# A change to a kernel

A Trainium2 kernel in raw Bass. Each change is traced through the code before it is run; then its result is given, and at the end why.

## The inputs

From the reference program:

~~~python
kernel_name = 'mk_seq_preln_d1_jaxref_r8_9670b2'
~~~

The reference program's inputs, by name, type and shape:

~~~text
L0_attn_x: float32 [16, 256, 128]
L0_attn_Wq: float32 [128, 128]
L0_attn_Wk: float32 [128, 128]
L0_attn_Wv: float32 [128, 128]
L0_attn_Wo: float32 [128, 128]
L0_ffn_Wqkv: float32 [6, 128, 3072]
L0_ffn_q_scale: float32 [6, 64]
L0_ffn_k_scale: float32 [6, 64]
L0_ffn_Wo: float32 [6, 1024, 128]
L0_ffn_ln_g: float32 [6, 128]
L0_ffn_ln_b: float32 [6, 128]
L0_ffn_W1: float32 [6, 128, 682]
L0_ffn_b1: float32 [6, 682]
L0_ffn_W2: float32 [6, 341, 128]
L0_ffn_b2: float32 [6, 128]
~~~

## The kernel

This version passes the check below. Parts that the changes do not touch are left out, as marked.

~~~python
from contextlib import ExitStack
import math
import concourse.bass as bass
from concourse import mybir
F32 = mybir.dt.float32
BF16 = mybir.dt.bfloat16
ALU = mybir.AluOpType
ACT = mybir.ActivationFunctionType
AX = mybir.AxisListType
P = 128
SEQS, SEQ, DIM = 16, 256, 128
TILES = SEQ // P
HA, DA = 16, 8
DEPTH, HEADS, DH = 6, 16, 64
INNER = HEADS * DH
# ... lines 16 to 27 left out
TABLE_SET = "natural_log_exp_and_others"
def need(eng, sem, value):
    if isinstance(value, int) and value <= 0:
        return
    eng.wait_ge(sem, value)
def need_apart(eng, idle, sem, value):
    need(eng, sem, value)
    eng.sem_inc(idle, 1)
def build(nc, x_in, wq_t, wk_t, wv_t, wo_t, wqkv, q_scale, k_scale, wo2, ln_g, ln_b, w1, b1, w2, b2,
          c_ident, c_winmask, c_causal, c_headmask, c_rot, out):
    with ExitStack() as ctx:
        def sb(name, shape, dt=F32):
            return ctx.enter_context(nc.sbuf_tensor(name, shape, dt))
# ... lines 41 to 43 left out
        xres = sb("xres", [P, SEQS * TILES, DIM])
        x1 = sb("x1", [P, SEQS * TILES, DIM])
# ... lines 46 to 53 left out
        Wqkv = sb("Wqkv", [P, 3 * INNER])
# ... lines 55 to 65 left out
        AQ = [area1[:, 2, :], sb("AQb", [P, 2048])[:, :]]
# ... lines 67 to 85 left out
        xn = sb("xn", [P, TILES, DIM])
        xnT = sb("xnT", [P, SEQ])
        G = sb("G", [P, NF, SEQ])
# ... lines 89 to 95 stand in the diff
        lw = sb("lw", [P, 6, TILES])
        statsb = sb("statsb", [P, TILES, 6])
# ... lines 98 to 112 left out
        V = [a.rearrange("p (t n) -> p t n", t=TILES) for a in (area2[:, 2048:4096], area5[:, :])]
# ... lines 114 to 117 left out
        names = ("d_x d_x2 d_wa d_wap d_rot d_c d_wq d_wk d_wv d_qks d_wo d_ln d_ff d_out i_const i_zero i_pad i_dve i_pool i_sp i_guess i_pe d_id d_wav d_hm "
                 "a_lnc a_lnr a_lnn a_xh a_xt a_xe a_qk a_qe a_ke a_km a_v a_ve a_s a_mx a_e a_t a_te "
                 "a_pv a_oe a_rc a_mu a_td i_slot a_on a_wo a_x1 b_lnc b_lnr b_lnn "
# ... lines 121 to 127 stand in the diff
         a_pv, a_oe, a_rc, a_mu, a_td, i_slot, a_on, a_wo, a_x1, b_lnc, b_lnr, b_lnn,
# ... lines 129 to 135 stand in the diff
        TR = [ps[:, 6, :], ps[:, 7, :]]
        N_CONST = 2
# ... lines 138 to 168 left out
            return (P0k[:, k, :, 0:P], P0k[:, k, :, P:SEQ], P1k[:, k, :, :])[int(b[1])]
        def block_seen(b):
# ... lines 171 to 185 stand in the diff
            return len(order) * n + order.index(x) + 1
        def upto(n):
            return min(n, UNITS - 1) if isinstance(n, int) else n
        def stack_steps(eng, step, lags):
# ... lines 190 to 201 left out
        def layer_of(u, lag, layer):
            return layer - 1 if isinstance(u, int) and u < lag else layer
        def place(h):
            return (h % 2) * PAIRS + h // 2
        def unit(u, back):
            if isinstance(u, int):
                k = (u - back) % SEQS * TILES
                return slice(k, k + TILES)
            return bass.ds((u - back) * TILES, TILES)
        @block.sync
        def _(sp):
# ... lines 213 to 266 left out
            def step(n, u, par, live, layer):
                now, one, two, three = live
                first = isinstance(u, int) and u == 0 and 0 < layer < DEPTH
# ... lines 270 to 292 left out
        def _(pool):
# ... lines 294 to 329 left out
            def make_sines(l):
# ... lines 331 to 333 left out
                for j in range(2):
                    sc = qks[:, j, :].unsqueeze(1).broadcast_to([P, TILES, DH])
                    pool.tensor_tensor(tab[:, :, j, 0:h], rot[:, :, 2 * j + 1, 0:h], sc[:, :, h:DH],
                                       ALU.mult).then_inc(s_tab, 1)
                    pool.tensor_tensor(tab[:, :, j, h:DH], rot[:, :, 2 * j + 1, h:DH], sc[:, :, 0:h],
                                       ALU.mult).then_inc(s_tab, 1)
                pool.wait_ge(s_tab, 6 * l + 6)
            def stage_x(n, u):
                need(pool, s_xt, n)
                need_apart(pool, i_pool, s_x, n + 1)
                pool.tensor_copy(xst[:, :, :], xres[:, unit(u, 0), :]).then_inc(s_st, 1)
            def keep_x2(n, u, last):
# ... lines 346 to 355 stand in the diff
                q4 = QH[:, col].rearrange("p (h d) -> p h d", d=DH)
# ... lines 357 to 363 stand in the diff
                T = 2 * n + t
                col = slice(j * INNER, (j + 1) * INNER)
# ... lines 366 to 378 stand in the diff
                p3 = Pr[:, t, :].rearrange("p (h k) -> p h k", h=HEADS)
                pool.tensor_tensor(p3, p3, lsum[:, 1, :].unsqueeze(2).broadcast_to([P, HEADS, 2 * WIN]),
                                   ALU.mult).then_inc(s_pn, 1)
            def step(n, u, par, live, layer):
                now, one, two, three = live
# ... lines 384 to 421 stand in the diff
                act.activation(w[:, 1, :], m[:, :, 1], ACT.Ln, bias=eps_c).then_inc(lsem, 1)
                need(act, lsem, 2 * n + 1)
                act.activation(w[:, 2, :], w[:, 1, :], ACT.Exp, bias=guess_c, scale=-0.5).then_inc(lsem, 1)
# ... lines 425 to 449 left out
            def a_step(n, par, head, mid, tail):
# ... lines 451 to 463 left out
                if mid:
                    need(act, a_t, NBLK * (n - 1))
                    if isinstance(n, int) and n == 1:
# ... lines 467 to 473 stand in the diff
                    a_evac(n - 1, "02")
# ... lines 475 to 490 left out
            def x_evac(n, par):
# ... lines 492 to 494 left out
                act.activation(xsT[h:DIM, par, 1:SEQ + 1], home("x")[h:DIM, 0:SEQ], ACT.Copy).then_inc(s_xe, 1)
            def exps(n, t):
                need(act, s_sub, 4 * n + 2 * t + 2)
                act.activation(Pr[:, t, :], Pr[:, t, :], ACT.Exp).then_inc(s_exp, 1)
            def gelus(n, c):
                m = FCH[c][1]
                need(act, s_h, 3 * n + c + 1)
                act.activation(G[0:m, c, :], home(f"h{c}")[0:m, SEQ:2 * SEQ], ACT.Gelu,
                               bias=b1s[0:m, 1, c:c + 1]).then_inc(s_gl, 1)
# ... lines 504 to 516 stand in the diff
            def squares(n, t, j):
                col = slice(j * INNER, (j + 1) * INNER)
                need(act, (s_hq, s_hk)[j], 4 * n + 2 * t + 2)
                act.activation(SQ[:, col], QH[:, col], ACT.Square).then_inc((s_sqq, s_sqk)[j], 1)
            def norm_guess(n, t):
                T = 2 * n + t
                need(act, s_fl, T + 1)
                act.activation(ss[:, 2, :], ss[:, 1, :], ACT.Ln).then_inc(s_lg, 1)
                need(act, s_lg, T + 1)
                act.activation(ss[:, 3 + t, :], ss[:, 2, :], ACT.Exp, bias=guess_c, scale=-0.5).then_inc(s_iv, 1)
            def v_evac(n, part, par):
                t, h = int(part[0]), int(part[1])
                need(act, s_pv, nth(n, PARTS["V"], part))
                act.activation(V[par][:, t, 512 * h:512 * h + 512], home("V" + part), ACT.Copy).then_inc(s_ve, 1)
            def turn_evac(n, x):
# ... lines 532 to 534 left out
                if x[0] == "k":
                    at = slice(WIN + P * t, WIN + P * t + P)
                    act.activation(kT[:, 4 * g:4 * g + 4, at], tr, ACT.Copy).then_inc(s_te, 1)
                else:
                    if x == "q10":
# ... lines 540 to 552 stand in the diff
                need(act, s_o, 2 * n + g + 1)
                c = 4 * g + 2 * b
                act.activation(oT[:, c:c + 2, :], ps[:, VALUE_HOME[g][b], :].rearrange("p (c n) -> p c n", c=2),
                               ACT.Copy).then_inc(s_oe, 1)
            def xn_evac(n, layer):
                need(act, s_xn, n + 1)
                act.wait_ge(d_ln, 32 * (layer + 1))
# ... lines 560 to 643 stand in the diff
            def moments(n, chain, src, st, m):
# ... lines 645 to 647 left out
                need_apart(dve, i_dve, chain, 2 * n + 1)
# ... lines 649 to 651 left out
            def newton(n, rsem, nsem, m, w):
                need(dve, rsem, 2 * n + 2)
                z, sq, y = w[:, 2, :], w[:, 3, :], w[:, 4, :]
                dve.tensor_tensor(sq, z, z, ALU.mult).then_inc(nsem, 1)
# ... lines 656 to 703 left out
            def a_step(n, par, head, mid, tail):
# ... lines 705 to 742 left out
                if isinstance(n, int) and n == 0:
                    dve.wait_ge(d_x2, 16)
            attention_steps(dve, a_step)
            a_gather(SEQS - 1)
# ... lines 747 to 758 stand in the diff
            def soft_sum(n, t):
                T = 2 * n + t
                need(dve, s_exp, T + 1)
                dve.tensor_reduce(lsum[:, 0, :], Pr[:, t, :].rearrange("p (h k) -> p h k", h=HEADS), AX.X, ALU.add).then_inc(s_sum, 1)
                need(dve, s_sum, T + 1)
                need(dve, s_pn, T)
                dve.reciprocal(lsum[:, 1, :], lsum[:, 0, :]).then_inc(s_rl, 1)
            def turn(n, t):
                T = 2 * n + t
                need(dve, s_pn, T + 1)
                dve.transpose(PTr[t][:, :, :, :].rearrange("p b h i -> p h b i"), Pr[:, t, :]).then_inc(s_T, 1)
            def gated(n, c):
                m = FCH[c][1]
                need(dve, s_gl, 3 * n + c + 1)
                dve.scalar_tensor_tensor(H[0:m, c, :], home(f"h{c}")[0:m, 0:SEQ], b1s[0:m, 0, c:c + 1],
                                         G[0:m, c, :], ALU.add, ALU.mult).then_inc(s_g, 1)
            def sum_q(n, t):
                T = 2 * n + t
                need(dve, s_sqq, T + 1)
                dve.tensor_reduce(ss[:, 0, 0:HEADS], SQ[:, 0:INNER].rearrange("p (h d) -> p h d", d=DH), AX.X, ALU.add).then_inc(s_rq, 1)
            def sum_k(n, t):
                T = 2 * n + t
                need(dve, s_sqk, T + 1)
                dve.tensor_reduce(ss[:, 0, HEADS:], SQ[:, INNER:].rearrange("p (h d) -> p h d", d=DH), AX.X, ALU.add).then_inc(s_rk, 1)
            def floor_norms(n, t):
                T = 2 * n + t
                need(dve, s_rq, T + 1)
                need(dve, s_rk, T + 1)
                dve.tensor_scalar(ss[:, 1, :], ss[:, 0, :], NORM_FLOOR * NORM_FLOOR, None, ALU.max, ALU.max,
                                  accum_out=junk[:, :]).then_inc(s_fl, 1)
                dve.tensor_scalar(small[:, t, 0, :], ss[:, 0, :], NORM_FLOOR * NORM_FLOOR, None, ALU.max).then_inc(s_nw, 1)
# ... lines 790 to 796 stand in the diff
                dve.wait_ge(s_nw, 4 * T + 2)
                dve.tensor_tensor(w, w, z, ALU.mult).then_inc(s_nw, 1)
                dve.wait_ge(s_nw, 4 * T + 3)
                dve.scalar_tensor_tensor(y, w, NEWTON, z, ALU.subtract, ALU.mult, reverse0=True).then_inc(s_nw, 1)
            def load_cosines(l):
                dve.wait_ge(s_tab, 6 * l + 2)
                dve.tensor_copy(cosp, ctab[:, :, :, :]).then_inc(s_ct, 1)
                dve.wait_ge(s_ct, l + 1)
# ... lines 805 to 829 stand in the diff
            def shifted(t):
                return x2s[:, t, 0:3:2, :]
            def x2_moments(n):
# ... lines 833 to 836 left out
                last.then_inc(s_lnc, 1)
# ... lines 838 to 852 left out
            def layer_norm(n):
                y = lnp[:, 1, :]
                dve.wait_ge(s_lnn, 4 * n + 4)
                for t in range(TILES):
                    last = dve.scalar_tensor_tensor(xn[:, t, :].rearrange("p (a e) -> p a e", a=2), shifted(t), mv[:, t, 0:1],
# ... lines 858 to 860 left out
            def step(n, u, par, live, layer):
                now, one, two, three = live
                begin = isinstance(n, int) and n == 0
                if now:
                    if isinstance(u, int) and u == 0:
                        load_cosines(layer)
                    if begin:
# ... lines 868 to 928 stand in the diff
            def a_turn(n, mid):
# ... lines 930 to 984 left out
            def a_output(n):
# ... lines 986 to 992 left out
            def a_step(n, par, head, mid, tail):
                old = 1 - par
# ... lines 995 to 1067 left out
                    a_scores(n, 6, par)
            pe.wait_ge(d_id, 16)
# ... lines 1070 to 1096 stand in the diff
                              W1[:, half * FF + f0:half * FF + f0 + m], xnT[:, :], start=True, stop=True)
                last.then_inc(s_h, 1)
            def project(n, kind, part, par):
                t, h = int(part[0]), int(part[1])
                at, done = (("Q", s_pq), ("K", s_pk), ("V", s_pv))[("Q", "K", "V").index(kind)]
                w0 = ("Q", "K", "V").index(kind) * INNER + 512 * h
                mm(home(kind + part), xsT[:, par, t * P:(t + 1) * P], Wqkv[:, w0:w0 + 512],
                   start=True, stop=True).then_inc(done, 1)
# ... lines 1105 to 1125 left out
            def turn(n, x):
                j, t, g = "qk".index(x[0]), int(x[1]), int(x[2])
                for c in range(4):
                    at = j * INNER + g * 512 + c * P
                    last = tp(home(x)[:, c * P:(c + 1) * P], AQ[t][:, at:at + P], ident[:, :])
# ... lines 1131 to 1138 stand in the diff
                        for k in range(2):
                            half = slice(DH * k, DH * k + DH)
                            last = mm(ps[32 * w:32 * w + 32, SCORE_HOME[k], 2 * WIN * c:2 * WIN * (c + 1)],
                                      qT[half, c, 32 * w:32 * w + 32], kT[half, c, k0:k0 + 2 * WIN],
                                      start=False, stop=True, skip_group_check=True)
# ... lines 1144 to 1150 stand in the diff
                        last = mm(home("y")[:, t * P:(t + 1) * P], H[0:k, c, t * P:(t + 1) * P], W2[0:k, c, :],
                                  start=(c == 0), stop=(c == NF - 1))
                last.then_inc(s_y, 1)
            def step(n, u, par, live, layer):
                now, one, two, three = live
                old = 1 - par
                static = isinstance(u, int)
                first = static and u == 0
                begin = isinstance(n, int) and n == 0
                loaded = 16 * (layer + 1)
                if begin:
                    pe.wait_ge(a_oe, SEQS)
# ... lines 1163 to 1278 stand in the diff
    f = np.float32
# ... lines 1280 to 1290 left out
    half = np.arange(0, DH, 2, dtype=f)
# ... lines 1292 to 1324 left out
~~~

## The check

Each version is built for the chip and then run in the instruction-level simulator with its race detector on. The run must end, and the outputs must be finite and agree with the reference within bounds. A version can fail by a data race, a semaphore race, a deadlock, NaN or inf, wrong values, a read of memory that it has not written, or a refusal by the build. The simulator fills memory that was never written with NaN and refuses most reads of bytes that still belong to an earlier tile.

## Change 1, to the kernel above

~~~diff
--- before.py
+++ after.py
@@ -89,7 +89,6 @@
         H = sb("H", [P, NF, SEQ])
         ss = sb("ss", [P, 5, 2 * HEADS])
         mx = sb("mx", [P, HEADS])
-        inv0 = sb("inv0", [P, 2 * HEADS])
         lsum = sb("lsum", [P, 2, HEADS])
         stats = sb("stats", [P, TILES, 6])
         mv = sb("mv", [P, TILES, 2])
@@ -121,7 +120,7 @@
                  "s_x s_st s_xt s_xe s_pq s_pk s_pv s_sqq s_sqk s_rq s_rk s_fl s_lg s_iv s_nw s_hq s_hk "
                  "s_aq s_ak s_bq s_bk s_rot s_tr s_te s_mk s_sc s_mx s_sub s_exp s_sum s_rl s_pn s_T "
                  "s_o s_oe s_ve s_wo s_r1 d_sh s_lnc s_lnr s_lnn s_ln s_xn s_xne s_h s_gl s_g s_y s_xc "
-                 "s_tab s_ct s_nq s_nk s_n0 s_half d_bd0 d_bd1")
+                 "s_tab s_ct s_nq s_nk s_n0 s_half d_wv1 d_bd0 d_bd1")
         S = {n: sem(n) for n in names.split()}
         (d_x, d_x2, d_wa, d_wap, d_rot, d_c, d_wq, d_wk, d_wv, d_qks, d_wo, d_ln, d_ff, d_out, i_const, i_zero, i_pad, i_dve, i_pool, i_sp, i_guess, i_pe, d_id, d_wav, d_hm,
          a_lnc, a_lnr, a_lnn, a_xh, a_xt, a_xe, a_qk, a_qe, a_ke, a_km, a_v, a_ve, a_s, a_mx, a_e, a_t, a_te,
@@ -129,7 +128,7 @@
          s_x, s_st, s_xt, s_xe, s_pq, s_pk, s_pv, s_sqq, s_sqk, s_rq, s_rk, s_fl, s_lg, s_iv, s_nw, s_hq, s_hk,
          s_aq, s_ak, s_bq, s_bk, s_rot, s_tr, s_te, s_mk, s_sc, s_mx, s_sub, s_exp, s_sum, s_rl, s_pn, s_T,
          s_o, s_oe, s_ve, s_wo, s_r1, d_sh, s_lnc, s_lnr, s_lnn, s_ln, s_xn, s_xne, s_h, s_gl, s_g, s_y, s_xc,
-         s_tab, s_ct, s_nq, s_nk, s_n0, s_half, d_bd0, d_bd1) = [S[n] for n in names.split()]
+         s_tab, s_ct, s_nq, s_nk, s_n0, s_half, d_wv1, d_bd0, d_bd1) = [S[n] for n in names.split()]
         cosp = ps[:, 2, 0:SEQ].rearrange("p (t j d) -> p t j d", t=TILES, j=2)
         small = ps[:, 2, SEQ:SEQ + 192].rearrange("p (t a h) -> p t a h", t=TILES, a=3)
         lnp = ps[:, 2, 448:452].rearrange("p (a t) -> p a t", t=TILES)
@@ -171,15 +170,17 @@
             return TURN[b].rearrange("p (h q) -> p h q", h=4)
         UNITS = DEPTH * SEQS
         STATIC = 4
-        HOME = {"x": 1, "xn": 1, "h0": 4, "h1": 0, "h2": 7, "y": 4, "out": 7,
-                "Q00": 0, "Q01": 1, "Q10": 0, "Q11": 4, "K00": 6, "K01": 5, "K10": 0, "K11": 7,
-                "V00": 4, "V01": 3, "V10": 1, "V11": 7,
-                "q00": 5, "q01": 4, "q10": 4, "q11": 4, "k00": 1, "k01": 4, "k10": 0, "k11": 5}
-        SCORE_HOME = (6, 3)
-        VALUE_HOME = ((3, 7), (5, 0))
-        PARTS = {"Q": ("01", "00", "10", "11"), "K": ("01", "00", "11", "10"), "V": ("10", "00", "11", "01")}
-        TURNS = ("q00", "q01", "k00", "k01", "q10", "q11", "k10", "k11")
-        EVICTED = ("q01", "q00", "k00", "k01", "q10", "k10", "k11", "q11")
+        HOME = {"x": 1, "xn": 7, "h0": 7, "h1": 0, "h2": 3, "y": 3, "out": 6,
+                "Q00": 0, "Q01": 1, "Q10": 7, "Q11": 4, "K00": 3, "K01": 0, "K10": 6, "K11": 4,
+                "V00": 5, "V01": 0, "V10": 7, "V11": 6,
+                "q00": 6, "q01": 6, "q10": 6, "q11": 6, "k00": 0, "k01": 7, "k10": 1, "k11": 1}
+        SCORE_HOME = (5, 4)
+        VALUE_HOME = ((7, 0), (7, 1))
+        PARTS = {"Q": ("00", "01", "10", "11"), "K": ("00", "01", "11", "10"), "V": ("00", "10", "11", "01")}
+        TURNS = ("k01", "q01", "k00", "q00", "k10", "q10", "k11", "q11")
+        EVICTED = ("k01", "q01", "k00", "q00", "q10", "k10", "k11", "q11")
+        MASKED = ("01", "00", "10", "11")
+        SUBTRACTED = ("01", "00", "11", "10")
         def home(x):
             return ps[:, HOME[x], :]
         def nth(n, order, x):
@@ -346,10 +347,10 @@
                 need_apart(pool, i_pool, s_r1, n + 1)
                 x2 = x2s[:, :, 0:2, :].rearrange("p t a e -> p t (a e)")
                 if last:
-                    whole = x1[:, unit(u, 2), :]
+                    whole = x1[:, unit(u, 3), :]
                     pool.tensor_tensor(whole, whole, x2, ALU.add).then_inc(s_xc, 1)
                 else:
-                    pool.tensor_copy(xres[:, unit(u, 2), :], x2).then_inc(s_xc, 1)
+                    pool.tensor_copy(xres[:, unit(u, 3), :], x2).then_inc(s_xc, 1)
             def sines(n, t, j):
                 col = slice(j * INNER, (j + 1) * INNER)
                 h = DH // 2
@@ -357,7 +358,7 @@
                 b4 = BQ[:, col].rearrange("p (h d) -> p h d", d=DH)
                 s4 = tab[:, t, j, :].unsqueeze(1).broadcast_to([P, HEADS, DH])
                 need(pool, (s_hq, s_hk)[j], 4 * n + 2 * t + 2)
-                need(pool, s_rot, 4 * n + 1 + j if t else 4 * n - 1 + j)
+                need(pool, s_rot, 4 * n + 1 + j if t else 4 * n - j)
                 for here, there in ((slice(0, h), slice(h, DH)), (slice(h, DH), slice(0, h))):
                     pool.tensor_tensor(b4[:, :, here], q4[:, :, there], s4[:, :, here], ALU.mult).then_inc((s_bq, s_bk)[j], 1)
             def rotated(n, t, j):
@@ -366,13 +367,6 @@
                 need(pool, (s_bq, s_bk)[j], 2 * T + 2)
                 need(pool, (s_aq, s_ak)[j], T + 1)
                 pool.tensor_tensor(AQ[t][:, col], AQ[t][:, col], BQ[:, col], ALU.add).then_inc(s_rot, 1)
-            def over_norms(n, j):
-                a3 = AQ[0][:, j * INNER:(j + 1) * INNER].rearrange("p (h d) -> p h d", d=DH)
-                if j == 0:
-                    need(pool, s_nw, 8 * n + 4)
-                need(pool, s_rot, 4 * n + 1 + j)
-                pool.tensor_tensor(a3, a3, inv0[:, j * HEADS:(j + 1) * HEADS].unsqueeze(2).broadcast_to([P, HEADS, DH]),
-                                   ALU.mult).then_inc(s_n0, 1)
             def normalise(n, t):
                 T = 2 * n + t
                 need(pool, s_rl, T + 1)
@@ -384,38 +378,38 @@
                 if now:
                     stage_x(n, u)
                 if one:
-                    rotated(n - 1, 0, 1)
-                if two:
-                    normalise(n - 2, 0)
-                if one:
                     sines(n - 1, 1, 1)
-                    over_norms(n - 1, 0)
                 if two:
                     normalise(n - 2, 1)
                 if one:
-                    sines(n - 1, 1, 0)
-                    over_norms(n - 1, 1)
+                    rotated(n - 1, 1, 1)
                     rotated(n - 1, 1, 0)
-                    rotated(n - 1, 1, 1)
+                if three:
+                    keep_x2(n - 3, u, layer_of(u, 3, layer) == DEPTH - 1)
                 if now:
                     if isinstance(u, int) and u == 0:
                         if n == 0:
                             make_cosines(0)
                         make_sines(layer)
+                    sines(n, 0, 0)
                     sines(n, 0, 1)
-                    sines(n, 0, 0)
                     rotated(n, 0, 0)
-                if two:
-                    keep_x2(n - 2, u, layer_of(u, 2, layer) == DEPTH - 1)
+                    rotated(n, 0, 1)
+                    sines(n, 1, 0)
+                if one:
+                    normalise(n - 1, 0)
                 if isinstance(u, int) and u == SEQS - 1 and layer < DEPTH - 1:
                     make_cosines(layer + 1)
-            stack_steps(pool, step, 2)
+            stack_steps(pool, step, 3)
         @block.scalar
         def _(act):
             act.dma_start(Wa[:, 0, :], wq_t).then_inc(d_wa, 16)
             act.preload_act_table_set(TABLE_SET)
             def load_qkv(l, part, done):
                 col = slice(part * INNER, (part + 1) * INNER)
+                act.dma_start(Wqkv[:, col], wqkv[l][:, col]).then_inc(done, 16)
+            def load_v(l, half, done):
+                col = slice(2 * INNER + 512 * half, 2 * INNER + 512 * half + 512)
                 act.dma_start(Wqkv[:, col], wqkv[l][:, col]).then_inc(done, 16)
             def rsqrt_guess(n, ready, lsem, m, w):
                 need(act, ready, 2 * n + 2)
@@ -467,7 +461,8 @@
                         act.wait_ge(i_zero, 2)
                         load_qkv(0, 0, d_wq)
                         load_qkv(0, 1, d_wk)
-                        load_qkv(0, 2, d_wv)
+                        load_v(0, 0, d_wv)
+                        load_v(0, 1, d_wv1)
                     a_exp(n - 1, 5)
                     a_exp(n - 1, 6)
                     a_exp(n - 1, 7)
@@ -504,13 +499,15 @@
             def keep_raw(n, j, part):
                 kind, done, kept = (("Q", s_pq, s_hq), ("K", s_pk, s_hk))[j]
                 t, h = int(part[0]), int(part[1])
-                if t == 0 and h:
+                if t == 0 and h == 0:
                     need(act, (s_bq, s_bk)[j], 4 * n)
                     need(act, (s_aq, s_ak)[j], 2 * n)
-                    need(act, (s_sqq, s_sqk)[j], 2 * n)
-                if t and (h == j or isinstance(n, int)):
+                    if j == 0 or isinstance(n, int):
+                        need(act, (s_sqq, s_sqk)[j], 2 * n)
+                if t and h == j:
                     need(act, (s_bq, s_bk)[j], 4 * n + 2)
                     need(act, (s_aq, s_ak)[j], 2 * n + 1)
+                    need(act, (s_sqq, s_sqk)[j], 2 * n + 1)
                 need(act, done, nth(n, PARTS[kind], part))
                 at = j * INNER + 512 * h
                 act.activation(QH[:, at:at + 512], home(kind + part), ACT.Copy).then_inc(kept, 1)
@@ -540,13 +537,14 @@
                         need(act, s_sc, 2 * n + 1)
                     act.activation(qT[:, 4 * g:4 * g + 4, :], tr, ACT.Copy).then_inc(s_te, 1)
             def put_mask(n, t, g):
-                if t and g == 0:
-                    need(act, s_sub, 4 * n + 1)
-                if t == 0:
-                    if g:
-                        need(act, s_oe, 4 * n - 3)
-                    else:
-                        need(act, s_hk, nth(upto(n + 1), PARTS["K"], "00"))
+                if t == 0 and g:
+                    need(act, s_sub, nth(n - 1, SUBTRACTED, "11"))
+                elif t == 0:
+                    need(act, s_ve, nth(n, PARTS["V"], "00"))
+                elif g == 0:
+                    need(act, s_sub, nth(n, SUBTRACTED, "00"))
+                else:
+                    need(act, s_hk, nth(upto(n + 1), PARTS["K"], "11"))
                 act.activation(ps[:, SCORE_HOME[g], :].rearrange("p (h k) -> p h k", k=2 * WIN),
                                wmask_f[:, t, :].unsqueeze(1).broadcast_to([P, HEADS // 2, 2 * WIN]), ACT.Copy).then_inc(s_mk, 1)
             def o_evac(n, g, b):
@@ -560,84 +558,93 @@
                 act.activation(xnT[:, :], home("xn")[:, 0:SEQ], ACT.Identity, bias=lnb[:, :], scale=lng[:, :]).then_inc(s_xne, 1)
             def step(n, u, par, live, layer):
                 now, one, two, three = live
-                swap = isinstance(u, int) and 0 < layer < DEPTH
+                more = isinstance(u, int) and u == SEQS - 1 and layer < DEPTH - 1
+                swap = isinstance(u, int) and u == 0 and 0 < layer < DEPTH
                 if now:
                     x_evac(n, par)
-                if two:
-                    exps(n - 2, 1)
-                if one:
-                    v_evac(n - 1, "11", 1 - par)
-                    keep_raw(n - 1, 0, "10")
-                    keep_raw(n - 1, 0, "11")
-                    if swap and u == 0:
-                        load_qkv(layer, 0, d_wq)
+                if one:
+                    v_evac(n - 1, "00", 1 - par)
+                    v_evac(n - 1, "10", 1 - par)
+                    if swap:
+                        load_v(layer, 0, d_wv)
+                    put_mask(n - 1, 0, 0)
+                if now:
+                    keep_raw(n, 0, "00")
+                if one:
+                    turn_evac(n - 1, "q00")
+                if three:
+                    rsqrt_guess(n - 3, s_lnc, s_lnr, mv, lw)
+                if now:
+                    keep_raw(n, 0, "01")
+                if one:
+                    norm_guess(n - 1, 1)
+                if now:
+                    keep_raw(n, 1, "00")
+                    squares(n, 0, 0)
                 if three:
                     xn_evac(n - 3, layer_of(u, 3, layer))
-                    act.preload_act_table_set("gelu_and_others")
-                if one:
-                    v_evac(n - 1, "01", 1 - par)
-                    if swap and u == 0:
-                        load_qkv(layer, 2, d_wv)
-                if three:
-                    gelus(n - 3, 0)
-                if now:
-                    keep_raw(n, 1, "01")
-                if three:
-                    gelus(n - 3, 1)
-                if now:
-                    keep_raw(n, 1, "00")
-                if three:
-                    gelus(n - 3, 2)
-                if one:
-                    squares(n - 1, 1, 0)
-                    turn_evac(n - 1, "q01")
-                if three:
-                    act.preload_act_table_set(TABLE_SET)
                 if now:
                     if isinstance(n, int) and n == 0:
                         rsqrt_guess(SEQS - 1, b_lnc, b_lnr, mvb, lwb)
-                    keep_raw(n, 0, "01")
-                    keep_raw(n, 0, "00")
-                if one:
-                    put_mask(n - 1, 0, 0)
-                    turn_evac(n - 1, "q00")
-                    norm_guess(n - 1, 1)
-                    turn_evac(n - 1, "k00")
+                    keep_raw(n, 1, "01")
+                if three:
+                    act.preload_act_table_set("gelu_and_others")
+                    gelus(n - 3, 0)
+                if one:
+                    v_evac(n - 1, "11", 1 - par)
+                if now:
+                    squares(n, 0, 1)
+                if three:
+                    gelus(n - 3, 1)
+                if one:
+                    turn_evac(n - 1, "q10")
+                    turn_evac(n - 1, "k10")
+                if now:
+                    keep_raw(n, 0, "10")
+                if three:
+                    gelus(n - 3, 2)
+                if now:
+                    keep_raw(n, 0, "11")
+                    if more:
+                        load_qkv(layer + 1, 0, d_wq)
+                if three:
+                    act.preload_act_table_set(TABLE_SET)
+                if one:
+                    exps(n - 1, 0)
+                    turn_evac(n - 1, "k11")
                 if two:
                     o_evac(n - 2, 0, 0)
                 if one:
-                    turn_evac(n - 1, "k01")
-                    put_mask(n - 1, 0, 1)
-                if now:
-                    squares(n, 0, 1)
+                    turn_evac(n - 1, "q11")
+                if now:
+                    keep_raw(n, 1, "11")
+                if one:
+                    put_mask(n - 1, 1, 0)
+                    put_mask(n - 1, 1, 1)
+                if now:
+                    norm_guess(n, 0)
+                    keep_raw(n, 1, "10")
+                    if more:
+                        load_qkv(layer + 1, 1, d_wk)
                 if two:
                     o_evac(n - 2, 0, 1)
                     o_evac(n - 2, 1, 0)
-                if now:
-                    squares(n, 0, 0)
-                if two:
                     o_evac(n - 2, 1, 1)
                 if now:
-                    v_evac(n, "10", par)
-                if one:
-                    turn_evac(n - 1, "q10")
-                    put_mask(n - 1, 1, 0)
-                    exps(n - 1, 0)
-                    put_mask(n - 1, 1, 1)
-                    turn_evac(n - 1, "k10")
-                    turn_evac(n - 1, "k11")
-                    turn_evac(n - 1, "q11")
-                if now:
-                    norm_guess(n, 0)
-                    keep_raw(n, 1, "11")
-                    keep_raw(n, 1, "10")
-                    if isinstance(u, int) and u == SEQS - 1 and layer < DEPTH - 1:
-                        load_qkv(layer + 1, 1, d_wk)
                     squares(n, 1, 1)
-                if two:
-                    rsqrt_guess(n - 2, s_lnc, s_lnr, mv, lw)
-                if now:
-                    v_evac(n, "00", par)
+                    squares(n, 1, 0)
+                if one:
+                    exps(n - 1, 1)
+                if now:
+                    put_mask(n, 0, 1)
+                if one:
+                    v_evac(n - 1, "01", 1 - par)
+                    if swap:
+                        load_v(layer, 1, d_wv1)
+                if now:
+                    turn_evac(n, "k01")
+                    turn_evac(n, "q01")
+                    turn_evac(n, "k00")
             stack_steps(act, step, 3)
         @block.vector
         def _(dve):
@@ -747,12 +754,12 @@
             a_divide(SEQS - 1)
             s3 = [ps[:, b, :].rearrange("p (h k) -> p h k", k=2 * WIN) for b in SCORE_HOME]
             def row_max(n, t, g):
-                if g == 0:
-                    need(dve, s_sc, 2 * n + t + 1)
+                need(dve, s_sc, 2 * n + t + 1)
                 dve.tensor_reduce(mx[:, 8 * g:8 * g + 8], s3[g], AX.X, ALU.max).then_inc(s_mx, 1)
             def less_max(n, t, g):
-                T = 2 * n + t
-                need(dve, s_mx, 2 * T + g + 1)
+                need(dve, s_mx, nth(n, SUBTRACTED, f"{t}{g}"))
+                if t == 0 and g:
+                    need(dve, s_T, 2 * n - 1)
                 dve.tensor_tensor(Pr[:, t, 512 * g:512 * g + 512].rearrange("p (h k) -> p h k", k=2 * WIN), s3[g],
                                   mx[:, 8 * g:8 * g + 8].unsqueeze(2).broadcast_to([P, HEADS // 2, 2 * WIN]),
                                   ALU.subtract).then_inc(s_sub, 1)
@@ -790,7 +797,7 @@
             def inverse_norms(n, t):
                 T = 2 * n + t
                 v, w, z = small[:, t, 0, :], small[:, t, 1, :], ss[:, 3 + t, :]
-                y = small[:, t, 2, :] if t else inv0[:, :]
+                y = small[:, t, 2, :]
                 need(dve, s_nw, 4 * T + 1)
                 need(dve, s_iv, T + 1)
                 dve.tensor_tensor(w, v, z, ALU.mult).then_inc(s_nw, 1)
@@ -805,25 +812,26 @@
             def cosines(n, t, j):
                 col = slice(j * INNER, (j + 1) * INNER)
                 need(dve, (s_hq, s_hk)[j], 4 * n + 2 * t + 2)
-                if t == 0 and j == 0:
-                    need(dve, s_tr, nth(n - 1, TURNS, "q00"))
+                if t and j == 0:
+                    need(dve, s_tr, nth(n - 1, TURNS, "q11"))
                 dve.tensor_tensor(AQ[t][:, col].rearrange("p (h d) -> p h d", d=DH),
                                   QH[:, col].rearrange("p (h d) -> p h d", d=DH),
                                   cosp[:, t, j, :].unsqueeze(1).broadcast_to([P, HEADS, DH]),
                                   ALU.mult).then_inc((s_aq, s_ak)[j], 1)
-            def over_norms(n, j):
-                a3 = AQ[1][:, j * INNER:(j + 1) * INNER].rearrange("p (h d) -> p h d", d=DH)
-                need(dve, s_nw, 8 * n + 8)
-                need(dve, s_rot, 4 * n + 3 + j)
-                dve.tensor_tensor(a3, a3, small[:, 1, 2, j * HEADS:(j + 1) * HEADS].unsqueeze(2).broadcast_to([P, HEADS, DH]),
-                                  ALU.mult).then_inc((s_nq, s_nk)[j], 1)
+            def over_norms(n, t, j):
+                a3 = AQ[t][:, j * INNER:(j + 1) * INNER].rearrange("p (h d) -> p h d", d=DH)
+                need(dve, s_nw, 8 * n + 4 * t + 4)
+                need(dve, s_rot, 4 * n + (4 - j if t else 1 + j))
+                dve.tensor_tensor(a3, a3, small[:, t, 2, j * HEADS:(j + 1) * HEADS].unsqueeze(2).broadcast_to([P, HEADS, DH]),
+                                  ALU.mult).then_inc((s_nq, s_nk)[j] if t else s_n0, 1)
             def residual2(n, u, last):
                 need(dve, s_y, n + 1)
                 need(dve, s_xc, n + 1)
-                xr = (x1 if last else xres)[:, unit(u, 2), :]
+                xr = (x1 if last else xres)[:, unit(u, 3), :]
                 dve.tensor_tensor(xr, home("y")[:, 0:SEQ].rearrange("p (t e) -> p t e", t=TILES), xr, ALU.add).then_inc(s_x, 1)
             def residual1(n, u):
                 need(dve, s_wo, n + 1)
+                need(dve, s_xc, n)
                 dve.tensor_tensor(x2s[:, :, 0:2, :].rearrange("p t a e -> p t (a e)"),
                                   home("out")[:, 0:SEQ].rearrange("p (t e) -> p t e", t=TILES),
                                   xres[:, unit(u, 2), :], ALU.add).then_inc(s_r1, 1)
@@ -868,61 +876,65 @@
                         a_residual(SEQS - 1)
                     cosines(n, 0, 0)
                 if one:
-                    inverse_norms(n - 1, 1)
-                    over_norms(n - 1, 0)
-                    over_norms(n - 1, 1)
+                    over_norms(n - 1, 1, 0)
+                    row_max(n - 1, 0, 1)
+                if three:
+                    gated(n - 3, 0)
+                if one:
+                    less_max(n - 1, 0, 1)
+                    row_max(n - 1, 0, 0)
+                if three:
+                    gated(n - 3, 1)
+                if now:
+                    cosines(n, 0, 1)
+                if one:
+                    less_max(n - 1, 0, 0)
+                if three:
+                    gated(n - 3, 2)
                 if now:
                     sum_k(n, 0)
                     if begin:
                         x1_norm(SEQS - 1)
-                if one:
-                    row_max(n - 1, 0, 0)
-                    row_max(n - 1, 0, 1)
-                    less_max(n - 1, 0, 0)
-                    less_max(n - 1, 0, 1)
-                if now:
                     sum_q(n, 0)
+                    cosines(n, 1, 0)
+                    floor_norms(n, 0)
+                if one:
+                    soft_sum(n - 1, 0)
+                if now:
+                    inverse_norms(n, 0)
+                    cosines(n, 1, 1)
+                if one:
+                    row_max(n - 1, 1, 1)
+                    row_max(n - 1, 1, 0)
+                    less_max(n - 1, 1, 1)
+                    less_max(n - 1, 1, 0)
+                if now:
+                    sum_q(n, 1)
                 if two:
                     residual1(n - 2, u)
                 if now:
-                    cosines(n, 0, 1)
-                    floor_norms(n, 0)
-                if one:
-                    soft_sum(n - 1, 0)
+                    sum_k(n, 1)
+                if one:
+                    soft_sum(n - 1, 1)
+                    turn(n - 1, 0)
+                if now:
+                    floor_norms(n, 1)
+                if three:
+                    residual2(n - 3, u, layer_of(u, 3, layer) == DEPTH - 1)
                 if two:
                     x2_moments(n - 2)
                 if one:
-                    row_max(n - 1, 1, 0)
-                    row_max(n - 1, 1, 1)
-                    less_max(n - 1, 1, 0)
-                    less_max(n - 1, 1, 1)
+                    turn(n - 1, 1)
+                if now:
+                    over_norms(n, 0, 1)
+                    over_norms(n, 0, 0)
                 if two:
                     ln_roots(n - 2)
                     layer_norm(n - 2)
                 if now:
-                    inverse_norms(n, 0)
-                if one:
-                    soft_sum(n - 1, 1)
-                if now:
-                    cosines(n, 1, 1)
-                if one:
-                    turn(n - 1, 0)
-                if two:
-                    gated(n - 2, 0)
-                if one:
-                    turn(n - 1, 1)
-                if two:
-                    gated(n - 2, 1)
-                    gated(n - 2, 2)
-                if now:
-                    cosines(n, 1, 0)
-                    sum_k(n, 1)
-                    sum_q(n, 1)
-                if two:
-                    residual2(n - 2, u, layer_of(u, 2, layer) == DEPTH - 1)
-                if now:
-                    floor_norms(n, 1)
-            stack_steps(dve, step, 2)
+                    inverse_norms(n, 1)
+                    over_norms(n, 1, 1)
+            stack_steps(dve, step, 3)
         @block.tensor
         def _(pe):
             mm, tp = pe.matmul, pe.transpose
@@ -1070,27 +1082,26 @@
             attention_steps(pe, a_step)
             def turn_x(n):
                 need(pe, s_st, n + 1)
-                need(pe, s_ve, nth(n - 1, PARTS["V"], "10"))
                 for t in range(TILES):
                     last = tp(home("x")[:, t * P:(t + 1) * P], xst[:, t, :], ident[:, :])
                 last.then_inc(s_xt, 1)
             def turn_xn(n):
                 need(pe, s_ln, n + 1)
-                if isinstance(n, int):
-                    need(pe, s_ve, nth(upto(n + 2), PARTS["V"], "10"))
+                need(pe, s_ve, nth(upto(n + 2), PARTS["V"], "10"))
                 for t in range(TILES):
                     last = tp(home("xn")[:, t * P:(t + 1) * P], xn[:, t, :], ident[:, :])
                 last.then_inc(s_xn, 1)
             def hidden(n, c):
                 if c == 0:
                     need(pe, s_xne, n + 1)
-                    need(pe, s_hq, nth(upto(n + 2), PARTS["Q"], "11"))
+                elif c == 1:
+                    need(pe, s_hk, nth(upto(n + 3), PARTS["K"], "01"))
+                    if isinstance(n, int):
+                        need(pe, s_ve, nth(upto(n + 1), PARTS["V"], "01"))
+                else:
+                    need(pe, s_hk, nth(upto(n + 3), PARTS["K"], "00"))
                     if isinstance(n, int):
                         need(pe, s_x, SEQS + n)
-                elif c == 1:
-                    need(pe, s_hq, nth(upto(n + 2), PARTS["Q"], "10"))
-                else:
-                    need(pe, s_ve, nth(upto(n + 2), PARTS["V"], "11"))
                 f0, m = FCH[c]
                 for half in range(2):
                     last = mm(home(f"h{c}")[0:m, half * SEQ:(half + 1) * SEQ],
@@ -1131,8 +1142,8 @@
                 last.then_inc(s_tr, 1)
             def scores(n, t):
                 need_apart(pe, i_pe, s_mk, 4 * n + 2 * t + 2)
-                need_apart(pe, i_pe, s_te, max(nth(n, EVICTED, x) for x in ("k01", "q00")) if isinstance(n, int) and t == 0
-                           else nth(n, EVICTED, "q11" if t else "k01"))
+                if isinstance(n, int):
+                    need_apart(pe, i_pe, s_te, nth(n, EVICTED, "q11" if t else "q00"))
                 for c in range(PAIRS):
                     for w in range(NWIN):
                         k0 = P * t + WIN * w
@@ -1144,7 +1155,6 @@
                 last.then_inc(s_sc, 1)
             def feed_out(n):
                 need(pe, s_g, 3 * n + 3)
-                need(pe, s_te, nth(upto(n + 2), EVICTED, "q01"))
                 for t in range(TILES):
                     for c, (_, m) in enumerate(FCH):
                         k = m + (c == NF - 1)
@@ -1163,116 +1173,119 @@
                 if now:
                     turn_x(n)
                 if one:
-                    need(pe, s_hk, nth(n - 1, PARTS["K"], "10"))
-                    project(n - 1, "Q", "10", old)
-                    need(pe, s_hk, nth(n - 1, PARTS["K"], "11"))
-                    project(n - 1, "V", "11", old)
-                    need(pe, s_ve, nth(n - 1, PARTS["V"], "00"))
-                    project(n - 1, "Q", "11", old)
-                if now:
+                    if static and u == 1:
+                        pe.wait_ge(d_wv, loaded)
+                    project(n - 1, "V", "00", old)
+                    if static and u == 1:
+                        pe.wait_ge(d_wv1, loaded)
+                    need(pe, s_te, nth(n - 1, EVICTED, "k01"))
+                    project(n - 1, "V", "10", old)
+                if now:
+                    if first:
+                        pe.wait_ge(d_wq, loaded)
+                    need(pe, s_te, nth(n - 1, EVICTED, "k00"))
+                    need(pe, s_xe, n + 1)
+                    project(n, "Q", "00", par)
+                if one:
+                    need(pe, s_te, nth(n - 1, EVICTED, "q01"))
+                    turn(n - 1, "q00")
+                if now:
+                    project(n, "Q", "01", par)
+                    if begin:
+                        a_output(SEQS - 1)
                     if first:
                         pe.wait_ge(d_wk, loaded)
-                    need(pe, s_xe, n + 1)
+                    need(pe, s_x, SEQS + n - 3)
+                    project(n, "K", "00", par)
+                if one:
+                    need(pe, s_te, nth(n - 1, EVICTED, "q00"))
+                    project(n - 1, "V", "11", old)
+                if now:
+                    need(pe, s_hq, nth(n, PARTS["Q"], "00"))
                     project(n, "K", "01", par)
                 if three:
                     turn_xn(n - 3)
                 if one:
-                    need(pe, s_sub, 4 * (n - 2) + 4)
-                    project(n - 1, "V", "01", old)
-                if now:
-                    need(pe, s_sub, 4 * (n - 2) + 3)
-                    project(n, "K", "00", par)
-                    if begin:
-                        a_output(SEQS - 1)
+                    scores(n - 1, 0)
                 if three:
                     if static and u == 3:
                         pe.wait_ge(d_ff, 16 * N_FF * (layer + 1))
                     hidden(n - 3, 0)
+                if one:
+                    need(pe, s_nk, n)
+                    if static:
+                        need(pe, s_hq, nth(upto(n), PARTS["Q"], "01"))
+                    turn(n - 1, "k10")
+                if three:
                     hidden(n - 3, 1)
                     hidden(n - 3, 2)
                 if one:
-                    need(pe, s_n0, 2 * (n - 1) + 1)
-                    need(pe, s_hk, nth(upto(n), PARTS["K"], "01"))
-                    turn(n - 1, "q00")
+                    need(pe, s_nq, n)
+                    need(pe, s_ve, nth(n - 1, PARTS["V"], "11"))
+                    turn(n - 1, "q10")
+                if now:
                     need(pe, s_g, 3 * (n - 3) + 1)
                     if static:
-                        need(pe, s_hq, nth(n - 1, PARTS["Q"], "11"))
-                    turn(n - 1, "q01")
-                if now:
-                    if first:
-                        pe.wait_ge(d_wq, loaded)
-                    project(n, "Q", "01", par)
-                    need(pe, s_g, 3 * (n - 3) + 2)
-                    if static:
-                        need(pe, s_hq, nth(n - 1, PARTS["Q"], "10"))
-                    project(n, "Q", "00", par)
-                if three:
-                    feed_out(n - 3)
+                        need(pe, s_ve, nth(n - 1, PARTS["V"], "10"))
+                    if begin:
+                        pe.wait_ge(a_x1, SEQS)
+                    project(n, "Q", "10", par)
+                    need(pe, s_sub, nth(n - 1, SUBTRACTED, "01"))
+                    project(n, "Q", "11", par)
+                if one:
+                    need(pe, s_te, nth(n - 1, EVICTED, "k10"))
+                    turn(n - 1, "k11")
                 if two:
                     need_apart(pe, i_pe, d_bd0, 16 * N_BAND[0] * (n - 1))
                     need_apart(pe, i_pe, d_bd1, 16 * N_BAND[1] * (n - 1))
-                    need_apart(pe, i_pe, s_ve, nth(upto(n - 1), PARTS["V"], "01"))
+                    need_apart(pe, i_pe, s_hq, nth(upto(n), PARTS["Q"], "10"))
+                    need_apart(pe, i_pe, s_g, 3 * (n - 3) + 2)
                     values(n - 2, 0, 0, par)
-                if one:
-                    need(pe, s_n0, 2 * (n - 1) + 2)
-                    need(pe, s_hq, nth(upto(n), PARTS["Q"], "01"))
-                    turn(n - 1, "k00")
+                if now:
+                    need(pe, s_hq, nth(n, PARTS["Q"], "11"))
+                    project(n, "K", "11", par)
+                if one:
+                    need(pe, s_te, nth(n - 1, EVICTED, "q10"))
+                    turn(n - 1, "q11")
                 if two:
                     need_apart(pe, i_pe, s_half, 2 * (n - 2) + 1)
                     values(n - 2, 0, 1, par)
-                if one:
-                    need(pe, s_x, SEQS + n - 2)
-                    if static:
-                        need(pe, s_te, nth(n - 1, EVICTED, "q01"))
-                    turn(n - 1, "k01")
+                if three:
+                    feed_out(n - 3)
                 if two:
-                    need_apart(pe, i_pe, s_te, nth(upto(n - 1), EVICTED, "q00"))
-                    need_apart(pe, i_pe, s_hq, nth(upto(n), PARTS["Q"], "00"))
+                    need_apart(pe, i_pe, s_te, nth(upto(n - 1), EVICTED, "k11"))
+                    need_apart(pe, i_pe, s_oe, 4 * (n - 2) + 1)
                     values(n - 2, 1, 0, par)
                 if now:
-                    if first:
-                        pe.wait_ge(d_wv, loaded)
-                    need(pe, s_te, nth(n - 1, EVICTED, "k00"))
-                    if begin:
-                        need(pe, s_hq, 1)
-                    project(n, "V", "10", par)
+                    need(pe, s_te, nth(n - 1, EVICTED, "q11"))
+                    project(n, "K", "10", par)
                 if two:
                     need_apart(pe, i_pe, s_half, 2 * (n - 2) + 2)
                     values(n - 2, 1, 1, par)
                 if one:
-                    scores(n - 1, 0)
-                    need(pe, s_nq, n)
-                    turn(n - 1, "q10")
+                    scores(n - 1, 1)
                 if two:
                     if static and u == 2:
                         pe.wait_ge(d_wo, 16 * (layer + 1))
                     need(pe, s_oe, 4 * (n - 2) + 2)
+                    need(pe, s_hk, nth(upto(n), PARTS["K"], "10"))
                     output(n - 2, 0, 0)
                     output(n - 2, 1, 0)
                     need(pe, s_oe, 4 * (n - 2) + 4)
                     output(n - 2, 0, 1)
                     output(n - 2, 1, 1)
                 if one:
-                    need(pe, s_te, nth(n - 1, EVICTED, "q10"))
-                    turn(n - 1, "q11")
-                    need(pe, s_nk, n)
-                    turn(n - 1, "k10")
-                    turn(n - 1, "k11")
-                if now:
+                    project(n - 1, "V", "01", old)
+                if now:
+                    need(pe, s_n0, 2 * n + 1)
+                    turn(n, "k01")
+                    need(pe, s_n0, 2 * n + 2)
                     need(pe, s_r1, n - 1)
-                    if begin:
-                        pe.wait_ge(a_x1, SEQS)
                     if static:
-                        need(pe, s_ve, nth(n - 1, PARTS["V"], "11"))
-                    project(n, "K", "11", par)
-                    need(pe, s_te, nth(n - 1, EVICTED, "k10"))
-                    if begin:
-                        need(pe, s_hq, 2)
-                    project(n, "K", "10", par)
-                if one:
-                    scores(n - 1, 1)
-                if now:
-                    project(n, "V", "00", par)
+                        need(pe, s_hk, nth(n, PARTS["K"], "10"))
+                    turn(n, "q01")
+                    need(pe, s_ve, nth(n - 1, PARTS["V"], "01"))
+                    turn(n, "k00")
             stack_steps(pe, step, 3)
 def constants():
     import numpy as np
~~~

### Trace

1. Hunks in order.
- `inv0` goes. `d_wv1` is added at the same place in the name string and in the unpack.
- `HOME`, `SCORE_HOME=(5,4)`, `VALUE_HOME=((7,0),(7,1))`, `PARTS`, `TURNS` and `EVICTED` are remapped; `MASKED` and `SUBTRACTED` are new.
- Pool: `keep_x2` moves to lag 3, the `sines` wait becomes `4*n - j`, Pool's `over_norms` goes, and the step is reordered.
- ACT: V loads in halves (`d_wv`, `d_wv1`), with changed waits in `keep_raw` and `put_mask` and a new order.
- DVE: `row_max`, `less_max`, `cosines`, `over_norms`, both residuals, the order, lag 3.
- PE: waits in `turn_x`, `turn_xn`, `hidden`, `scores` and `feed_out`, and a new order.

2. `inv0`: `y = small[:, t, 2, :]` now holds t=0 as well, in PSUM bank 2. Its reader is `dve.tensor_tensor(a3, a3, small...)`, so one input is PSUM and the other SBUF. The Trainium skill allows a VectorE instruction one PSUM tensor input, and GpSimd none. Pool's reader was removed together with the buffer, so the move is legal.

3. Counts of `s_rot`. Pool issues (0,0), (0,1) in step n and (1,1), (1,0) in step n+1, giving 4n+1 to 4n+4 for unit n. `over_norms` waits `4n+1+j` for t=0, and `4-j` for t=1 gives 4n+3 for k and 4n+4 for q. `sines` at t=0 waits `4n-j`: 4n for q and 4n-1 for k, which are the rotations of n-1 that read the same half of BQ. All agree.

4. Order tables against the queues. PE turns unit n as k01, q01, k00 in step n, then q00, k10, q10, k11, q11: `TURNS`. ACT evacuates k01, q01, k00, q00, q10, k10, k11, q11: `EVICTED`. DVE's maxima and subtractions both run 01, 00, 11, 10: `SUBTRACTED`. Masks run 01, then 00, 10, 11, so `s_mk` 4n+2 and 4n+4 are right. V evacuations run 00, 10, 11, 01; Q runs 00, 01, 10, 11; K runs 00, 01, 11, 10.

5. PSUM banks along one middle PE step.
- Bank 1: `x(n)`, then Q01 after `s_xe`. Then k10(n-1): in a dynamic step its wait on Q01 is absent. Does anything order it? `hidden(n-3, 0)` waited `s_xne`, and ACT issues `xn_evac` after `keep_raw(n,0,"01")` on its FIFO. Closed. Next k11 (`s_te` k10), then values(1,1) (`s_te` k11), whose evacuation `output` awaits through `s_oe`.
- Bank 7: V10 after k01; `xn` after `s_ve` "10"; h0 after `s_xne`; Q10 after `s_g` 3(n-3)+1; values(0,0) after `s_hq` "10"; values(1,0) after `s_oe` +1; k01(n) after `s_oe` +4.
- Bank 0: Q00 after k00; K01 after `s_hq` "00"; h1 after `s_hk` "01"; values(0,1) after `s_g` +2; V01 after `s_oe` +4; k00 after `s_ve` "01".
- Bank 6: q00 after q01, V11 after q00, q10 after V11, q11 after q10, K10 after q11, `out` after `s_hk` "10", q01(n) after `s_r1`.
- Bank 3: K00 waits `SEQS+n-3`, exactly `residual2(n-4)`; h2 waits `s_hk` "00"; `y` waits all three `gated`.

6. Scores accumulate with `start=False`. The Trainium skill's PSUM page says an engine write leaves `has_written` alone, so a preceding matmul must have set the bits. Bank 5 has the 512-column V00 with `start=True`, and bank 4 has K11. Both cover all columns and partitions, and each mask follows the evacuation on ACT. The second masks wait `s_sub` 00 (bank 5) and K11 of n+1 (bank 4). Q11 waits `s_sub` "01" before taking bank 4 from `scores(n-1,0)`. Can V00(n-1) overwrite bank 5 before `less_max(n-2,1,0)` reads it? PE waited `s_n0` for n-1 first; DVE issues that after `soft_sum(n-2,1)`, which waited on exps, which waited `s_sub`. Closed.

7. SBUF reuse.
- `cosines(n,0,0)` no longer waits `s_tr`. It waits `s_hq` 4n+2, hence Q01(n), which PE issues after `turn(n-1,"q00")`; the tensor-engine page says MATMULs complete in program order. k00 and k01 are older. AQ[1] waits q11, the last turn.
- SQ: `squares(n,0,0)` follows `norm_guess(n-1,1)`, which needs both sums; `squares(n,1,*)` follows `norm_guess(n,0)`.
- x2s: `residual1(n-2)` needs `s_xc` n-2, so `keep_x2(n-3)` has read it.
- PTr: `turn(n-1,0)` comes after `residual1(n-2)`, whose `s_wo` needs values(n-2) and therefore both band DMA waits.
- Wqkv: Q, K and the V halves reload only after ACT has awaited all parts using them. PE at u=1 waits `d_wv` and `d_wv1` for `16*(layer+1)`.

8. Deadlock across steps. DVE step n holds `turn(n-1,1)`, which needs `normalise(n-1,1)` in Pool step n+1. Before that Pool issues `stage_x(n+1)` and `sines(n,1,1)`; the latter needs K10(n) from ACT step n, which needs only `floor_norms(n,0)`, earlier on DVE. Closed. DVE's `ln_roots(n-2)` and `inverse_norms(n,1)` need ACT step n+1. The work ahead of them is V00, V10, a mask, Q00, q00 and Q01, and q00 needs `over_norms(n,0,0)`, issued before `ln_roots`. Closed. Pool's `keep_x2(n-3)` needs `s_r1` from DVE step n-1. Closed.

9. Start and drain. At step 0, `rsqrt_guess(SEQS - 1, ...)` now precedes K01, while `cosines(0,0,1)` waits for K01. The old order put it before Q01, for which `cosines(0,0,0)` waited, so the moments must come before either. PE's `a_output` precedes K00, so no cycle shows. `s_x` 13 is met by the first-phase norms without unit 15's. In drain step 96, `out` in bank 6 follows q11(95), and the static `need_apart(... "q11")` in `scores` covers it.

10. Left out: the sync queue's stores and band copies, and the banks of `a_output`. Q00 and Q01 (banks 0 and 1) now precede `a_output`, after `pe.wait_ge(a_oe, SEQS)`. `a_x1` still guards the first bank 7 projection. Feeding `y` after the first values may matter to the order of sync's waits; the lines shown do not decide it.

11. No printed line gives a fault. The riskiest new access is `cosines(n,0,0)` over AQ[0] without its turn wait, closed by `need(dve, (s_hq, s_hk)[j], 4 * n + 2 * t + 2)` through Q01 behind q00 on PE. Residual risk lies in the unseen sync queue (a deadlock) and the first-phase banks (a race). The forecast is a pass.

Verdict before the run: it passes the check (chance of passing: 74 in 100).

### Result

The version passed the check. It also gave the right result on a Trainium2 chip.

## Why change 1 passed

A near version deadlocked:

~~~text
DeadlockException: Deadlock detected!
simulate(): machine quiescent with 26 timeline(s) still parked — deadlock:
  core 0 I-11254: parked on SemWait { wait: SyncWait { sync_type: semaphore, id: 194, ant_name: Some("s_lnr"), wait_mode: sem_ge_imm, wait_value: Some(2), wait_reg: None }, receive_overhead_ns: 7 }
  core 0 I-123: parked on SemWait { wait: SyncWait { sync_type: semaphore, id: 191, ant_name: Some("s_r1"), wait_mode: sem_ge_imm, wait_value: Some(2), wait_reg: None }, receive_overhead_ns: 0 }
[cut]
~~~

From that version to this one:

~~~diff
--- before.py
+++ after.py
@@ -926,10 +926,11 @@
                 if one:
                     turn(n - 1, 1)
+                if now:
+                    over_norms(n, 0, 1)
+                    over_norms(n, 0, 0)
                 if two:
                     ln_roots(n - 2)
                     layer_norm(n - 2)
                 if now:
-                    over_norms(n, 0, 1)
-                    over_norms(n, 0, 0)
                     inverse_norms(n, 1)
                     over_norms(n, 1, 1)
~~~

The order that the near version breaks is at the end of DVE's step. `ln_roots(n - 2)` needs `rsqrt_guess(n - 3, ...)` from ACT's next step. On ACT's queue that call sits behind `turn_evac(n, "k01")`, the first turn evacuation of unit n, near the end of step n, and in step n+1 behind the line `turn_evac(n - 1, "q00")`, which there serves unit n. PE may make the turn k01 only after `need(pe, s_n0, 2 * n + 1)`, and `over_norms(n, 0, 1)` gives that increment.

This version issues `over_norms(n, 0, 1)` and `over_norms(n, 0, 0)` before `ln_roots(n - 2)`, so the chain has no loop. The near version issues them after it. At n = 2, DVE waits for `s_lnr` at 2, the value unit 0 needs. ACT is held at `turn_evac(2, "k01")`, PE waits for `s_n0` at 5, and that increment lies behind DVE's own wait. The parked wait on `s_lnr` with value 2 fits this; the body of `ln_roots` is left out.

The wait on `s_r1` at 2 is a consequence: `residual1(1)` belongs to DVE's step 3. The message does not name its queue, which is likely sync.

The deciding rule comes from the code: a wait must not stand ahead, on its own in-order queue, of the instruction that leads to its release. The Trainium skill gives VectorE and ScalarE strict FIFO queues.

The trace in hindsight. Step 8 decided it: it put `over_norms(n,0,0)` before `ln_roots` on DVE as what frees ACT's step n+1. It did not name the earlier link, k01 and `over_norms(n,0,1)`, at the tail of ACT's step n.

Two statements in step 8 are false. "K10(n) from ACT step n, which needs only `floor_norms(n,0)`": on ACT it also follows `put_mask(n - 1, 1, 0)`, which waits `s_sub`, and on PE `values(n - 2, 1, 0)`. "The work ahead of them is V00, V10, a mask, Q00, q00 and Q01": `x_evac` heads that step too.

Steps 9 and 10 rested partly on left-out lines (first-phase norms, sync queue, banks of `a_output`). The pass settles those doubts for this run.

To carry over. When in-order queues are reordered across pipeline steps, follow each wait on a later step of another engine back through the tail of that engine's current step, and check that whatever releases the tail is issued before the wait.
